# A change to a kernel

A Trainium2 kernel in raw Bass. Each change is traced through the code before it is run; then its result is given, and at the end why.

## The inputs

From the reference program:

~~~python
kernel_name = 'mk_decoder_preln_d4_seqx_r8_9bbc5f'
~~~

The reference program's inputs, by name, type and shape:

~~~text
x: float32 [8, 128, 128]
ctx_2048: float32 [8, 120, 256]
mask_BxS2_if0: int32 [8, 120]
mask_BxS2_ik0: int32 [8, 120]
L0_attn_W_Q: float32 [128, 128]
L0_attn_W_K: float32 [128, 128]
L0_attn_W_V: float32 [128, 128]
L0_attn_W_O: float32 [128, 128]
L0_xattn_W_in: float32 [128, 128]
L0_xattn_b_in: float32 [128]
L0_xattn_g_res: float32 [128]
L0_xattn_g_init: float32 [256]
L0_ffn_gate_w: float32 [128, 8]
L0_ffn_gate_b: float32 [8]
L0_ffn_w1: float32 [8, 128, 512]
L0_ffn_b1: float32 [8, 512]
L0_ffn_w2: float32 [8, 512, 128]
L0_ffn_b2: float32 [8, 128]
L1_attn_ln1_g: float32 [128]
L1_attn_ln1_b: float32 [128]
L1_attn_ln2_g: float32 [128]
L1_attn_ln2_b: float32 [128]
L1_attn_W1: float32 [128, 512]
L1_attn_b1: float32 [512]
L1_attn_W2: float32 [512, 128]
L1_attn_b2: float32 [128]
L1_xattn_b: float32 [1]
L1_ffn_router_w: float32 [8, 128]
L1_ffn_router_b: float32 [8]
L1_ffn_lang_w: float32 [4, 128]
L1_ffn_lang_b: float32 [4]
L1_ffn_w1: float32 [8, 128, 512]
L1_ffn_b1: float32 [8, 512]
L1_ffn_w2: float32 [8, 512, 128]
L1_ffn_b2: float32 [8, 128]
L2_attn_W_in: float32 [128, 512]
L2_attn_conv_w: float32 [4, 256, 256]
L2_attn_conv_b: float32 [256]
L2_attn_W_x: float32 [256, 96]
L2_attn_W_dt: float32 [64, 256]
L2_attn_b_dt: float32 [256]
L2_attn_A_log: float32 [256, 16]
L2_attn_D: float32 [256]
L2_attn_W_out: float32 [256, 128]
L2_xattn_Wq: float32 [128, 1024]
L2_xattn_Wkv: float32 [256, 2048]
L2_xattn_null_kv: float32 [2, 64]
L2_xattn_Wout: float32 [1024, 128]
L2_xattn_ln_scale: float32 [128]
L2_xattn_ln_bias: float32 [128]
L2_ffn_shared_w1: float32 [256, 128]
L2_ffn_shared_w2: float32 [128, 256]
L2_ffn_expert_w1: float32 [8, 256, 128]
L2_ffn_expert_w2: float32 [8, 128, 256]
L2_ffn_router_w: float32 [8, 128]
L2_ffn_ln_gamma: float32 [128]
L2_ffn_ln_beta: float32 [128]
L3_attn_w_qkv: float32 [128, 384]
L3_attn_w_out: float32 [128, 128]
L3_xattn_W_in: float32 [128, 128]
L3_xattn_b_in: float32 [128]
L3_xattn_g_res: float32 [128]
L3_xattn_g_init: float32 [256]
L3_ffn_Wg: float32 [128, 8]
L3_ffn_bg: float32 [8]
L3_ffn_W1: float32 [8, 128, 512]
L3_ffn_b1: float32 [8, 512]
L3_ffn_W2: float32 [8, 512, 128]
L3_ffn_b2: float32 [8, 128]
~~~

## The kernel

This version passes the check below. Parts that the changes do not touch are left out, as marked.

~~~python
from contextlib import ExitStack
import numpy as np
import concourse.bass as bass
from concourse import mybir
F32 = mybir.dt.float32
F32R = mybir.dt.float32r
BF16 = mybir.dt.bfloat16
I32 = mybir.dt.int32
U16 = mybir.dt.uint16
ACT = mybir.ActivationFunctionType
ALU = mybir.AluOpType
AX = mybir.AxisListType
P = 128
B, S, D = 8, 128, 128
TOK = B * S
M, CTX = 120, 256
LN_EPS = 1e-5
HALF = 512
DEPOOL_EPS = 0.001
NEG = -1e30
# ... lines 21 to 23 left out
        self.sem, self.total = sem, 0
# ... lines 25 to 30 left out
        self.sem, self.base = sem, base
    def upto(self, n):
        return self.sem, n + self.base
class Chain:
    def __init__(self, eng, sem):
        self.eng, self.sem, self.base, self.n = eng, sem, 0, 0
        self.i, self.per = None, 0
    def step(self, ins):
        ins.then_inc(self.sem, 1)
        self.n += 1
    def settle(self):
        if self.i is None:
            if self.base + self.n:
                self.eng.wait_ge(self.sem, self.base + self.n)
        else:
            self.eng.wait_ge(self.sem, self.i * self.per + (self.base + self.n))
    def link(self, ins):
        self.step(ins)
        self.settle()
# ... lines 50 to 54 left out
def strided(flat, n, step, width):
    return bass.AP(tensor=flat.tensor, offset=flat.offset, ap=[flat.ap[0], [step, n], [1, width]])
def bcast(ap, axis, n):
    new = ap.unsqueeze(axis)
# ... lines 59 to 61 left out
class Norm:
    def __init__(self, k, src=None, again=False, eps=LN_EPS):
# ... lines 64 to 67 left out
    def vector(self, dve):
        k = self.k
        k.dchain.settle()
        if self.again:
            total = dve.tensor_scalar(k.var_eps[:, :], k.mv[:, :, 1], 1.0 + self.eps, self.eps ** 2, ALU.mult, ALU.add)
# ... lines 73 to 76 left out
        for b in range(B):
            dve.tensor_scalar(k.xn[:, b, :], self.src[:, b, :], k.mv[:, b, 0:1], k.rstd[:, b:b + 1],
                              ALU.subtract, ALU.mult).then_inc(self.xn_ready.sem, 1)
# ... lines 80 to 84 left out
def token_stats(k, dve, src, bs):
    for b in bs:
        k.dchain.step(dve.bn_stats(k.bn[:, b, :], src[:, b, :]))
    k.dchain.settle()
    for b in bs:
        k.dchain.step(dve.bn_aggr(k.mv[:, b, :], k.bn[:, b, :]))
# ... lines 91 to 108 left out
class Attention:
    UNITS = 4
    def __init__(self, k, norm, turn, kind, setup=None):
        self.k, self.norm, self.turn, self.kind = k, norm, turn, kind
        self.setup = setup
# ... lines 114 to 119 left out
        self.v = k.ctx.rearrange("t (b n) -> t b n", b=B)[:, :, P:CTX] if kind == "context" else k.v_tok if self.proj else k.xn
        self.q_all = k.q_all if self.proj else k.xnT
# ... lines 122 to 144 left out
    def each(self, eng, step, aside=None):
        step(0, 0)
        with eng.Fori(0, B // 2 - 1) as i:
            step(i, 1)
            step(i + 1, 0)
        if aside:
            aside(eng)
        step(B // 2 - 1, 1)
# ... lines 153 to 155 left out
    def tensor(self, pe):
# ... lines 157 to 159 left out
        if self.setup:
            self.setup.tensor_counts(pe)
            k.arrived(pe, "masks")
# ... lines 163 to 175 left out
        def aside(pe):
            pe.wait_ge(*self.p_ready.upto(4 * B))
            self.setup.tensor_second(pe)
        self.each(pe, sequence, aside if self.setup else None)
        self.out(pe, B // 2, 0)
    def project(self, pe):
# ... lines 182 to 189 left out
        if self.setup:
            self.setup.tensor_index(pe)
# ... lines 192 to 202 left out
    def scores(self, pe, i, p, u):
# ... lines 204 to 211 left out
        if self.kind == "context":
            pe.matmul(out, k.ones, bcast(k.key_row[:, bass.ts(b, M)], 1, self.per), start=True, stop=False)
# ... lines 214 to 253 left out
    def vector(self, dve):
        k, c = self.k, self.k.dchain
        if self.proj:
            self.keys(dve)
        if self.kind == "rope":
            self.setup.vector_counts(dve)
        else:
# ... lines 261 to 264 left out
            self.query_key_parts(dve, c, 0, 0)
            self.key_blocks(dve, 0, 0)
# ... lines 267 to 278 left out
        if self.setup:
            self.setup.vector_second(dve)
# ... lines 281 to 298 left out
    def keys(self, dve):
# ... lines 300 to 307 left out
        for h in range(2):
            for j in range(2):
# ... lines 310 to 312 left out
                k.dchain.step(dve.tensor_tensor(four(k.terms[h][:, q]), four(k.ps[:, 4 * h + 2 * j, :]),
                                                bcast(k.cosT, 1, 4), ALU.mult))
                dve.tensor_tensor(four(k.terms[h][:, r]), four(k.ps[:, 4 * h + 2 * j + 1, :]),
                                  bcast(k.sinT, 1, 4), ALU.mult).then_inc(self.turned_qk.sem, 1)
    def maxima(self, dve, i, p, u):
        k, c = self.k, self.k.dchain
# ... lines 319 to 322 left out
        dve.tensor_scalar(k.nmx[p][:, hs], k.mx[p][:, hs], -self.scale, None, ALU.mult)\
            .then_inc(self.max_ready.sem, 1)
    def turned_weights(self, dve, i, p, u):
        k = self.k
        b = 2 * i + p
        dve.wait_ge(*self.pt_done.upto(4 * b + u + 1))
        dve.wait_ge(*self.av_even.upto(2 * b + u // 2))
        n = self.per * P
        dve.tensor_copy(k.pT[0][0:self.T, :, :].rearrange("t h q -> t (h q)")[:, 0:n],
                        k.ps[0:self.T, PT0, 0:n]).then_inc(self.ptv_ready.sem, 1)
    def sums(self, dve, i, p, u):
        k, c = self.k, self.k.dchain
        dve.wait_ge(*self.p_ready.upto(4 * (2 * i + p) + u + 1))
        hs = slice(u * self.per, (u + 1) * self.per)
        c.link(dve.tensor_reduce(k.total[p][:, hs], k.p[p][:, hs, 0:self.T], AX.X, ALU.add))
        dve.reciprocal(k.rec[p][:, hs], k.total[p][:, hs]).then_inc(self.rec_ready.sem, 1)
    def residual(self, dve, i, p):
        k = self.k
        b = 2 * i + p
        base, dst = (k.xn, k.r) if self.kind == "self" else (k.x, k.x)
        dve.wait_ge(*self.y_done.upto(b))
        dve.tensor_tensor(dst[:, b - 1, :], base[:, b - 1, :], k.ps[:, MB, 0:P], ALU.add).then_inc(self.res_done.sem, 1)
    def pool(self, pool):
        k, c = self.k, self.k.pchain
        pool.wait_ge(*self.turn.xT_ready.upto(1))
        for p in range(2):
            c.step(pool.memset(k.v_block[p][:, 0:self.H, :], 0.0))
        if self.kind == "rope":
            pool.wait_ge(*self.turn.xT_ready.upto(2))
            for h in range(2):
                for j, dst in enumerate((k.q_all, k.k_all)):
                    pool.wait_ge(*self.turned_qk.upto(2 * h + j + 1))
# ... lines 355 to 364 stand in the diff
        self.query_key_parts(pool, c, 0, 1)
        self.key_blocks(pool, 0, 1)
        if self.proj:
            pool.wait_ge(*self.v_ready.upto(2))
        self.values_of(pool, 0, 0)
        def sequence(i, p, keys=True, values=True):
            self.normalise(pool, i, p, 0)
            if keys:
                self.query_key_parts(pool, c, i + 1, p)
            self.normalise(pool, i, p, 1)
            if keys:
                self.key_blocks(pool, i + 1, p)
            self.normalise(pool, i, p, 2)
            if values:
                self.values_of(pool, *((i, 1) if p == 0 else (i + 1, 0)))
            self.normalise(pool, i, p, 3)
        sequence(0, 0)
        with pool.Fori(0, B // 2 - 2) as i:
            c.enter(i, 2 * 2 * (1 if self.k_all is self.q_all else 2))
            sequence(i, 1)
            sequence(i + 1, 0)
        c.leave(B // 2 - 2)
        sequence(B // 2 - 2, 1)
        for p in range(2):
            sequence(B // 2 - 1, p, keys=False, values=p == 0)
    def query_key_parts(self, eng, c, i, p):
        k = self.k
        b = 2 * i + p
        eng.wait_ge(*self.s_done.upto(0 if isinstance(b, int) and b == 0 else 8 * i + (4 * p - 4)))
        self.parts(eng, c, i, p, self.q_all, P, k.q_high[p], k.q_low[p])
        if self.k_all is not self.q_all:
            self.parts(eng, c, i, p, self.k_all, self.T, k.k_high, k.k_low)
    def key_blocks(self, eng, i, p):
        k = self.k
        hm = k.head_of4 if self.per == 4 else k.head_of2
        high, low = (k.q_high[p], k.q_low[p]) if self.k_all is self.q_all else (k.k_high[:, 0:self.T], k.k_low[:, 0:self.T])
        for part, block in ((high, k.kb_high[p]), (low, k.kb_low[p])):
            t = eng.tensor_tensor(block[:, 0:self.per, 0:self.T], bcast(part.bitcast(F32), 1, self.per),
                                   bcast(hm, 2, self.T), ALU.mult)
        t.then_inc(self.kv_ready.sem, 1)
# ... lines 405 to 415 left out
    def normalise(self, pool, i, p, u):
# ... lines 417 to 420 left out
        pool.tensor_tensor(w, w, bcast(k.rec[p][:, hs], 2, self.T), ALU.mult).then_inc(self.pn_ready.sem, 1)
    def scalar(self, act):
        if self.proj:
            self.values(act)
        if self.setup:
            self.setup.scalar_index(act)
        if self.kind == "packed":
            self.queries(act)
        if self.setup:
            self.setup.scalar_counts(act)
# ... lines 431 to 440 left out
        self.each(act, sequence, self.setup.scalar_second if self.setup else None)
# ... lines 442 to 447 left out
    def queries(self, act):
        k = self.k
        for h in range(2):
            act.wait_ge(*self.qk_done.upto(2 * h + 1))
            act.activation(k.q_all[:, h * HALF:(h + 1) * HALF], k.ps[:, 2 * h, :], ACT.Copy).then_inc(self.q_ready.sem, 1)
# ... lines 453 to 477 left out
class Experts:
# ... lines 479 to 556 left out
    def biases(self, pe):
# ... lines 558 to 561 left out
        k.arrived(pe, "b2")
# ... lines 563 to 645 left out
    def vector(self, dve, stats=True, between=None):
        k, c = self.k, self.k.dchain
# ... lines 648 to 688 left out
    def split(self, dve, v, high, low, at):
        cols = slice(at, at + HALF)
        self.k.dchain.link(dve.tensor_copy(high[:, cols], v[:, cols]))
# ... lines 692 to 696 left out
    def add(self, dve, i, p, h, acc):
# ... lines 698 to 701 left out
        if p == "shared" or self.kind == "dense":
            ins = dve.tensor_tensor(acc[:, 4 * h:4 * h + 4, :], acc[:, 4 * h:4 * h + 4, :],
                                    k.ps[:, 4 + h, :].rearrange("s (b d) -> s b d", d=D), ALU.add)
        else:
            for j in range(4):
                t = 4 * h + j
                ins = dve.scalar_tensor_tensor(acc[:, t, :], k.ps[:, 4 + h, j * P:(j + 1) * P],
                                               k.w[:, bass.ds(2 * i + (8 * t + p), 1)], acc[:, t, :],
                                               ALU.mult, ALU.add)
        ins.then_inc(self.acc_done.sem, 1)
    def route(self, dve):
        k, c = self.k, self.k.dchain
# ... lines 714 to 720 left out
        if self.kind == "gate":
# ... lines 722 to 725 left out
            dve.tensor_tensor(W, W, L, ALU.mult).then_inc(self.w_ready.sem, 1)
            dve.wait_ge(*self.w_ready.upto(1))
            return
        if self.kind == "gelu":
# ... lines 730 to 736 left out
            c.link(dve.tensor_tensor(k.lp[:, :, 0:4], G4, bcast(k.peak[:, :], 2, 4), ALU.mult))
            c.link(dve.tensor_tensor(G4, k.lp[:, :, 0:4], k.lp[:, :, 1:5], ALU.add))
            for half in range(2):
                v = k.logit[:, :, 4 * half:4 * half + 4]
                c.link(dve.scalar_tensor_tensor(v, G4, 0.1, v, ALU.mult, ALU.add))
# ... lines 742 to 745 left out
        c.step(dve.tensor_tensor(k.more[:, :, :, :], other, mine, ALU.is_gt))
        c.link(dve.tensor_tensor(k.same[:, :, :, :], other, mine, ALU.is_equal))
        c.link(dve.tensor_tensor(k.same[:, :, :, :], k.same[:, :, :, :], bcast(k.lower, 1, B), ALU.mult))
# ... lines 749 to 759 left out
        if self.kind == "gelu":
            c.link(dve.tensor_tensor(L, L, W, ALU.mult))
        c.link(dve.tensor_reduce(k.peak[:, :], L, AX.X, ALU.add))
        c.link(dve.reciprocal(k.peak[:, :], k.peak[:, :]))
        if self.kind == "gelu":
            dve.tensor_tensor(W, L, bcast(k.peak[:, :], 2, 8), ALU.mult).then_inc(self.w_ready.sem, 1)
            dve.wait_ge(*self.w_ready.upto(1))
        else:
            c.link(dve.tensor_tensor(W, W, bcast(k.peak[:, :], 2, 8), ALU.mult))
class Depool:
    def __init__(self, k, norm, turn, w_inT, setup=None):
        self.k, self.norm, self.turn, self.w_inT, self.setup = k, norm, turn, w_inT, setup
        self.y_done = k.sig["dp_y_done"].take(2)
    def tensor(self, pe):
        k = self.k
        for h in range(2):
            if self.setup:
                for b in range(4 * h, 4 * h + 4):
                    self.setup.pick(pe, h, b, k.patches0)
# ... lines 779 to 789 left out
    def vector(self, dve):
        k = self.k
        for h in range(2):
            dve.wait_ge(*self.y_done.upto(h + 1))
            k.dchain.link(dve.tensor_tensor(k.x[:, 4 * h:4 * h + 4, :], k.x[:, 4 * h:4 * h + 4, :],
                                            k.ps[:, h, :].rearrange("s (b d) -> s b d", d=D), ALU.add))
            token_stats(k, dve, k.x, range(4 * h, 4 * h + 4))
class AfterNorm:
    def __init__(self, k, gain, bias, eps=LN_EPS):
# ... lines 799 to 808 left out
    def vector(self, dve):
        k, c = self.k, self.k.dchain
        c.settle()
        dve.tensor_scalar(k.var_eps[:, :], k.mv[:, :, 1], self.eps, None, ALU.add).then_inc(self.var_ready.sem, 1)
        for b in range(B):
            c.step(dve.scalar_tensor_tensor(k.xn[:, b, :], k.r[:, b, :], k.mv[:, b, 0:1], self.gain, ALU.subtract, ALU.mult))
        dve.wait_ge(*self.rstd_ready.upto(1))
        dve.wait_ge(*self.bias_in.upto(1))
        c.settle()
        for b in range(B):
            c.step(dve.scalar_tensor_tensor(k.x[:, b, :], k.xn[:, b, :], k.rstd[:, b:b + 1], k.x[:, b, :], ALU.mult, ALU.add))
        c.settle()
        token_stats(k, dve, k.x, range(B))
class DenseStart:
# ... lines 823 to 825 left out
    def pool(self, pool):
        k = self.k
        pool.wait_ge(*self.norm.xn_ready.upto(B))
        k.pchain.link(pool.tensor_tensor(k.r[:, :, :], k.xn[:, :, :], bcast(k.ln1_g, 1, B), ALU.mult))
# ... lines 830 to 833 left out
class Mamba:
# ... lines 835 to 867 left out
    def tensor(self, pe, beside):
        k = self.k
        pe.wait_ge(*self.turn.xT_ready.upto(2))
        k.arrived(pe, "mamba")
        k.arrived(pe, "selectors")
# ... lines 873 to 943 left out
    def scalar(self, act):
# ... lines 945 to 966 left out
        k.arrived(act, "mamba")
        act.activation(k.a_exp[:, :, :], k.a_log[:, :, :], ACT.Exp).then_inc(self.a_exp.sem, 1)
        for c in range(2):
            act.wait_ge(*self.z_ready.upto(c + 1))
            k.achain.step(act.activation(k.sp[:, c, :], k.sp[:, c, :], ACT.Exp))
# ... lines 972 to 974 left out
        k.achain.settle()
# ... lines 976 to 996 left out
    def vector(self, dve):
        k, c_ = self.k, self.k.dchain
        dve.wait_ge(*self.a_exp.upto(1))
        c_.step(dve.tensor_scalar(k.a_neg[:, :], k.a_exp[:, :, :].rearrange("p c n -> p (c n)"), -1.0, None, ALU.mult))
        for c in range(2):
# ... lines 1002 to 1005 left out
            dve.scalar_tensor_tensor(k.sp[:, c, :], k.delta[:, c, :], -1.0, k.delta[:, c, :], ALU.mult, ALU.min)\
# ... lines 1007 to 1010 left out
        c_.step(dve.tensor_copy(k.bc3[32:64, :], k.rest[32:64, :]))
# ... lines 1012 to 1014 left out
        for c in range(2):
# ... lines 1016 to 1018 left out
            dve.tensor_tensor(k.du[:, c, :], k.delta[:, c, :], k.u[:, c, :], ALU.mult).then_inc(self.du_ready.sem, 1)
        dve.wait_ge(*self.du_ready.upto(2))
        for c in range(2):
            c_.step(dve.memset(k.dA[c][:, :, 0:1], 0.0))
            c_.step(dve.memset(self.last_of(c), 0.0))
        c_.settle()
        dve.sem_inc(self.started.sem, 1)
        dve.wait_ge(*self.started.upto(1))
        with dve.Fori(0, self.N) as n:
            for c in range(2):
                dve.wait_ge(*self.b_done.upto(n + 1))
                dve.wait_ge(*self.scanned[c].upto(n))
                dve.tensor_tensor(k.dbu[c][:, :], k.ps[:, 0:2, :].rearrange("p a n -> p (a n)"), k.du[:, c, :],
                                  ALU.mult).then_inc(self.dbu_done.sem, 1)
# ... lines 1033 to 1035 left out
                dve.tensor_tensor_scan(k.s[c][:, :], k.dA[c][:, :, :].rearrange("p b t -> p (b t)"), k.dbu[c][:, :],
                                       0.0, ALU.mult, ALU.add).then_inc(self.scanned[c].sem, 1)
        for c in range(2):
# ... lines 1039 to 1042 left out
            c_.link(dve.tensor_scalar(k.s_last[:, c, :], k.s_last[:, c, :], k.cols[:, j:j + 1], None, ALU.mult))
# ... lines 1044 to 1047 left out
            dve.tensor_tensor(k.yg[:, c, :], k.yg[:, c, :], k.gate[:, c, :], ALU.mult).then_inc(self.yg_ready.sem, 1)
# ... lines 1049 to 1053 left out
    def pool(self, pool):
        k = self.k
        pool.wait_ge(*self.turn.xT_ready.upto(2))
        k.arrived(pool, "mamba")
# ... lines 1058 to 1062 left out
        with pool.Fori(0, self.N // 2) as i:
            for q in range(2):
                n = 2 * i + q
                for c in range(2):
# ... lines 1067 to 1069 left out
                    pool.tensor_tensor(k.sC[c][:, :], k.s[c][:, :], k.cb[q][:, :], ALU.mult)\
                        .then_inc(self.sc_ready[c].sem, 1)
class WideCross:
# ... lines 1073 to 1103 left out
    def pool(self, pool):
        k = self.k
        pool.wait_ge(*self.turn.xT_ready.upto(2))
        k.arrived(pool, "null_k")
# ... lines 1108 to 1121 left out
    def normalise(self, pool, n, u):
# ... lines 1123 to 1125 left out
        pool.tensor_tensor(w, w, bcast(k.rec[0][:, 4 * u:4 * u + 4], 2, self.T), ALU.mult).then_inc(self.pn_ready.sem, 1)
    def tensor(self, pe):
# ... lines 1128 to 1135 left out
        k.arrived(pe, "null_v")
        with pe.Fori(0, B - 1) as b:
# ... lines 1138 to 1142 left out
            self.keys(pe, b + 1, 0)
# ... lines 1144 to 1149 left out
            self.keys(pe, b + 1, 1)
# ... lines 1151 to 1167 left out
    def first_keys(self, pe, h):
        k = self.k
        k.arrived(pe, "wide_cross")
# ... lines 1171 to 1184 left out
    def keys(self, pe, n, h):
# ... lines 1186 to 1247 left out
    def vector(self, dve):
        k, c = self.k, self.k.dchain
# ... lines 1250 to 1285 left out
    def maxima(self, dve, n, u):
# ... lines 1287 to 1290 left out
        k.dchain.link(dve.tensor_reduce(k.mx[0][:, hs], src, AX.X, ALU.max))
        dve.tensor_scalar(k.nmx[0][:, hs], k.mx[0][:, hs], -0.125, None, ALU.mult).then_inc(self.max_ready.sem, 1)
    def sums(self, dve, n, u):
# ... lines 1294 to 1296 left out
        k.dchain.link(dve.tensor_reduce(k.total[0][:, hs], k.p[0][:, hs, 0:self.T], AX.X, ALU.add))
# ... lines 1298 to 1370 left out
LOADS = {"x": 1, "first": 1, "l0": 6, "lens": 1, "rows": len(ROWS), "routers": 3, "gates": 2, "pool_consts": 1,
         "lower": 1, "masks": 1, "selectors": 1, "ctx": 1, "keys": 2, "wide": len(WIDE) + 4, "b2": 24, "bit": 11, "l3": 2, "mamba": 6, "null_k": 2,
         "wide_cross": 3, "null_v": 1}
def constants():
# ... lines 1375 to 1388 left out
    causal = np.where(off >= 0, 0.0, NEG)
    band = np.where(np.abs(off) <= 32, 0.0, NEG)
# ... lines 1391 to 1395 left out
class Setup:
    def __init__(self, k):
# ... lines 1398 to 1417 left out
        self.ms_ready = t("ms_ready", 1)
# ... lines 1419 to 1422 left out
        self.keyrow = t("keyrow", 1)
    def tensor_first(self, pe):
        k = self.k
        k.arrived(pe, "first")
        k.arrived(pe, "l0")
# ... lines 1428 to 1432 left out
    def tensor_index(self, pe):
        k = self.k
        pe.wait_ge(*self.idx_ready.upto(1))
        pe.transpose(k.ps[0:M, 1, 0:B], k.idx[0:B, :], k.ident[0:B, 0:B]).then_inc(self.idx_turned.sem, 1)
        pe.wait_ge(*self.idxT_ready.upto(1))
        pe.wait_ge(*self.flipped.upto(1))
    def scalar_first(self, act):
        k = self.k
        for j in range(2):
            act.wait_ge(*self.w_turned.upto(j + 1))
            n = 4 - 2 * j
            act.activation(k.wT[:, 4 * j:4 * j + n, :].rearrange("p j e -> p (j e)"), k.ps[:, PT0 + j, 0:n * P],
                           ACT.Copy).then_inc(self.w_ready.sem, 1)
    def scalar_index(self, act):
        k = self.k
        act.wait_ge(*self.idx_turned.upto(1))
        act.activation(k.idxT[0:M, :], k.ps[0:M, 1, 0:B], ACT.Copy).then_inc(self.idxT_ready.sem, 1)
    def vector_first(self, dve):
        k, c = self.k, self.k.dchain
        dve.wait_ge(*self.w_ready.upto(1))
        for j in range(2):
            src = k.wT[:, j, :].rearrange("p (h j) -> p h j", j=8)
            dst = k.w_flip[:, j, :].rearrange("p (h j) -> p h j", j=8)
            c.step(dve.tensor_scalar(dst[:, :, 0:4], src[:, :, 4:8], -1.0, None, ALU.mult))
            t = dve.tensor_copy(dst[:, :, 4:8], src[:, :, 0:4])
            c.step(t) if j == 0 else t.then_inc(self.flipped.sem, 1)
        k.arrived(dve, "lens")
        c.link(dve.tensor_copy(k.lens[:, :], k.lens_i[:, :]))
        c.link(dve.tensor_tensor_scan(k.cum[:, :], k.ones[0:B, 0:M], k.lens[:, :], 0.0, ALU.mult, ALU.add))
# ... lines 1462 to 1472 stand in the diff
        pe.transpose(k.ps[:, 0, 0:NROWS], k.rows[0:NROWS, :], k.ident[0:NROWS, 0:NROWS]).then_inc(self.small_turned.sem, 1)
        k.arrived(pe, "routers")
        pe.transpose(k.ps[:, 6, 0:20], k.router_rows[0:20, :], k.ident[0:20, 0:20]).then_inc(self.small_turned.sem, 1)
        pe.wait_ge(*self.edges_ready.upto(1))
        for b in range(B):
            m = pe.matmul(k.ps[:, 2, 2 * b:2 * b + 1], k.edges[0:M, b, :], k.ones[0:M, 0:1], start=True, stop=True)
        m.then_inc(self.count_done.sem, 1)
        k.arrived(pe, "pool_consts")
        pe.wait_ge(*self.edge_ready.upto(1))
        pe.matmul(k.ps[:, 3, 0:B], k.upto_here, k.edge[:, :], start=True, stop=True).then_inc(self.plug_done.sem, 1)
        pe.wait_ge(*self.small_ready.upto(2))
        pe.wait_ge(*self.plug_ready.upto(1))
    def scalar_counts(self, act):
        k = self.k
        act.wait_ge(*self.small_turned.upto(1))
        act.activation(k.cols[:, :], k.ps[:, 0, 0:NROWS], ACT.Copy).then_inc(self.small_ready.sem, 1)
        act.wait_ge(*self.small_turned.upto(2))
        act.activation(k.routerT[:, :], k.ps[:, 6, 0:20], ACT.Copy).then_inc(self.small_ready.sem, 1)
    def vector_counts(self, dve):
        k, c = self.k, self.k.dchain
        k.arrived(dve, "pool_consts")
        dve.wait_ge(*self.idxT_ready.upto(1))
# ... lines 1495 to 1513 stand in the diff
        dve.wait_ge(*self.plug_ready.upto(1))
        for b in range(B):
            t = dve.tensor_scalar(k.pick[:, b, :], k.iota[:, 0:M], k.plug[:, b:b + 1], None, ALU.is_equal)
        t.then_inc(self.pick_ready.sem, 1)
    def pool_counts(self, pool):
        k, c = self.k, self.k.pchain
        pool.wait_ge(*self.ms_ready.upto(1))
        c.link(pool.tensor_tensor(k.ctx_ms[0:M, :], k.ctx_ms[0:M, :], bcast(k.minus_half[0:M, 0], 1, B), ALU.pow))
        pool.tensor_tensor(k.ctx_n[0:M, :, :], k.ctx[0:M, :].rearrange("p (b c) -> p b c", c=CTX)[:, :, 0:D],
                           bcast(k.ctx_ms[0:M, :], 2, D), ALU.mult).then_inc(self.ctxn_ready.sem, 1)
    def tensor_second(self, pe):
        k = self.k
        k.arrived(pe, "ctx")
        for b in range(B):
            for c in range(2):
                j = 2 * b + c
                if j >= 8 and j % 4 == 0:
                    pe.wait_ge(*self.ctxT_ready.upto(j // 4 - 1))
                t = pe.transpose(k.ps[:, j // 4 % 2, j % 4 * P:j % 4 * P + M],
                                 k.ctx[0:M, b * CTX + c * P:b * CTX + (c + 1) * P], k.ident[0:M, 0:M])
                if j % 4 == 3:
                    t.then_inc(self.ctx_turned.sem, 1)
        pe.wait_ge(*self.pick_ready.upto(1))
        for b in range(B):
            t = pe.transpose(k.ps[0:M, 2 + b // 4, b % 4 * P:(b % 4 + 1) * P], k.pick[:, b, :], k.ident)
            if b % 4 == 3:
                t.then_inc(self.pick_turned.sem, 1)
        pe.wait_ge(*self.ctxn_ready.upto(1))
# ... lines 1542 to 1557 left out
        k = self.k
        for j in range(4):
            act.wait_ge(*self.ctx_turned.upto(j + 1))
            src = k.ps[:, j % 2, :].rearrange("p (b c t) -> p c b t", b=2, c=2)[:, :, :, 0:M]
            dst = k.ctxT[:, :, 2 * j * M:2 * (j + 1) * M].rearrange("p c (b t) -> p c b t", t=M)
            for c in range(2):
                t = act.activation(dst[:, c], src[:, c], ACT.Copy)
            t.then_inc(self.ctxT_ready.sem, 1)
        for h in range(2):
            act.wait_ge(*self.pick_turned.upto(h + 1))
            act.activation(k.pickT[0:M, h * HALF:(h + 1) * HALF], k.ps[0:M, 2 + h, :], ACT.Copy)\
                .then_inc(self.pickT_ready.sem, 1)
        for h in range(2):
            act.wait_ge(*self.pooled_done.upto(h + 1))
            act.activation(k.pooled3[:, 4 * h:4 * h + 4, :].rearrange("p b d -> p (b d)"), k.ps[:, 2 + h, :], ACT.Copy)\
                .then_inc(k.pooled_ready.sem, 1)
    def vector_second(self, dve):
        k, c = self.k, self.k.dchain
        k.arrived(dve, "wide")
        four = lambda v: v[0:M].rearrange("p (b d) -> p b d", d=D)
        for h in range(2):
            q = slice(h * HALF, (h + 1) * HALF)
            dve.wait_ge(*self.spread_done.upto(h + 1))
            for dst, g in ((k.patches0, "g_init0"), (k.patches3, "g_init3")):
                c.step(dve.tensor_tensor(four(dst[:, q]), four(k.ps[:, h, :]), bcast(k.wide[g][0:M], 1, 4), ALU.mult))
        c.settle()
        for dst, bias in ((k.patches0, "b_in0"), (k.patches3, "b_in3")):
            t = dve.tensor_tensor(four(dst), four(dst), bcast(k.wide[bias][0:M], 1, B), ALU.add)
            if bias == "b_in0":
# ... lines 1587 to 1592 stand in the diff
        t = lambda name, n: k.sig["bw_" + name].take(n)
        self.scale_ready = t("scale_ready", 1)
        self.rounded = t("rounded", 1)
        self.turned = t("turned", 9)
        self.in_sbuf = t("in_sbuf", 9)
    def vector(self, dve):
        k, c = self.k, self.k.dchain
        k.arrived(dve, "bit")
        for j, (raw, n, width) in enumerate(((k.bit_raw1, 18, P), (k.bit_raw2, 9, 2 * P))):
            sc = k.bit_scale[:, 18 * j:18 * j + n]
            c.link(dve.tensor_reduce(sc, raw[:, :, :], AX.X, ALU.add, apply_absolute_value=True))
            c.link(dve.tensor_scalar(sc, sc, 1.0 / width, 1e-5, ALU.mult, ALU.max))
        c.step(dve.tensor_scalar(k.bit_half[:, :], k.bit_scale[:, :], 0.5, None, ALU.mult))
        dve.tensor_scalar(k.bit_mhalf[:, :], k.bit_scale[:, :], -0.5, None, ALU.mult).then_inc(self.scale_ready.sem, 1)
    def pool(self, pool):
        k, c = self.k, self.k.pchain
        pool.wait_ge(*self.scale_ready.upto(1))
        for j, (raw, n, width) in enumerate(((k.bit_raw1, 18, P), (k.bit_raw2, 9, 2 * P))):
            for t in range(n):
                q = slice(18 * j + t, 18 * j + t + 1)
                scale, times = (k.bit_scale[:, q], ALU.mult) if j else (1.0, ALU.mult)
                c.step(pool.tensor_scalar(k.bit_up[:, 0:width], raw[:, t, :], k.bit_half[:, q], scale, ALU.is_gt, times))
                c.link(pool.tensor_scalar(k.bit_down[:, 0:width], raw[:, t, :], k.bit_mhalf[:, q], scale, ALU.is_lt, times))
                last = pool.tensor_tensor(raw[:, t, :], k.bit_up[:, 0:width], k.bit_down[:, 0:width], ALU.subtract)
                if j == 1 and t == n - 1:
                    last.then_inc(self.rounded.sem, 1)
                else:
                    c.link(last)
    def tensor(self, pe):
# ... lines 1622 to 1657 left out
class Kit:
    def arrived(self, eng, group):
        eng.wait_ge(self.loads[group], 16 * LOADS[group])
# ... lines 1661 to 1686 left out
def decoder(nc, a, out):
    ctx = ExitStack()
    with ctx:
        k = Kit()
        k.sig = {n: Signal(ctx.enter_context(nc.semaphore(n))) for n in SIGNALS}
        k.loads = {n: ctx.enter_context(nc.semaphore("ld_" + n)) for n in LOADS}
        k.ring_loaded = [Signal(ctx.enter_context(nc.semaphore(f"ring_loaded{p}"))) for p in range(2)]
        k.signs_copied = [Signal(ctx.enter_context(nc.semaphore(f"signs_copied{p}"))) for p in range(2)]
        preset = ctx.enter_context(nc.semaphore("preset"))
        stored = ctx.enter_context(nc.semaphore("stored"))
        chains = [ctx.enter_context(nc.semaphore(n)) for n in ("vector_chain", "scalar_chain", "pool_chain")]
# ... lines 1698 to 1701 left out
        keep = Arena(ctx.enter_context(nc.sbuf_tensor("keep", [P, KEEP_WORDS], F32)))
        work = Arena(ctx.enter_context(nc.sbuf_tensor("work", [P, WORK_WORDS], F32)))
        k.ps = ctx.enter_context(nc.psum_tensor("banks", [P, 8, HALF], F32))
# ... lines 1705 to 1714 left out
        k.mv, k.bn = keep.take(B, 2), keep.take(B, 6)
# ... lines 1716 to 1734 left out
        k.ctx, k.ctxT = keep.take(B * CTX), keep.take(2, B * M)
        k.pooled_raw = keep.take(B, D)
        k.key_row, k.key_b, k.null_k = keep.take(B * M), keep.take(1), keep.take(1)
# ... lines 1738 to 1746 left out
        at = keep.at
        k.bit_raw1, k.bit_raw2 = keep.take(18, P), keep.take(9, 2 * P)
        keep.rewind(at)
        k.wq, k.wkv, k.wout = keep.take(8 * P), keep.take(2, 2048), keep.take(8, D)
        rounded = Arena(ctx.enter_context(nc.sbuf_tensor("rounded", [P, ROUNDED_WORDS], F32R)))
        k.bit_w1T, parts = rounded.take(9 * 256), rounded.take(4 * HALF)
        k.signs = [rounded.take(2 * P) for _ in range(2)]
        rounded.rewind(0)
        k.q_high, k.q_low = ([rounded.take(P) for _ in range(2)] for _ in range(2))
        k.kb_high, k.kb_low = ([rounded.take(4, P) for _ in range(2)] for _ in range(2))
        k.k_high, k.k_low = (rounded.take(P) for _ in range(2))
        k.w1_high, k.w1_low = ([parts[:, (2 * j + p) * HALF:(2 * j + p + 1) * HALF] for p in range(2)] for j in range(2))
        k.x_parts, k.bit_x_parts = ([v[:, j * TOK:(j + 1) * TOK] for j in range(2)] for v in (k.bit_w1T, parts))
        k.p = [work.take(16, P) for _ in range(2)]
        k.pT = [work.take(4, P) for _ in range(2)]
        k.mx, k.nmx = ([work.take(16) for _ in range(2)] for _ in range(2))
        k.total, k.rec = ([work.take(16) for _ in range(2)] for _ in range(2))
        at = work.at
        k.terms = [v.rearrange("p h t -> p (h t)") for v in k.p]
        k.q_all, k.k_all, k.v_tok = work.take(TOK), work.take(TOK), work.take(B, D)
        k.oT = work.take(P)
        late = work.take(3 * P)
        k.upto_here, k.iota, k.filter = (late[:, j * P:(j + 1) * P] for j in range(3))
        k.idxT, k.edge, k.plug = work.take(B), work.take(B), work.take(B)
        k.ctx_mv, k.ctx_ms = work.take(B, 2), work.take(B)
        k.w_raw = k.terms[0][:, TOK:TOK + 6 * P].rearrange("p (a b) -> p a b", a=6)
        k.rows, k.router_rows = k.pT[1][:, 0, :], k.pT[1][:, 1, :]
        k.w_flip = k.pT[0][:, 0:2, :]
        k.l0_qk = [k.wT[:, 0, :], k.w_flip[:, 0, :], k.wT[:, 1, :], k.w_flip[:, 1, :]]
        k.edges = k.xn
        k.lens, k.cum, k.idx, lens = (k.k_all[0:B, j * M:(j + 1) * M] for j in range(4))
        k.lens_i, k.key_mask = lens.bitcast(I32), k.q_all[0:1, 0:B * M].bitcast(I32)
        k.pick = k.pooled_raw.rearrange("p b t -> p (b t)")[:, 0:B * M].rearrange("p (b t) -> p b t", b=B)
        k.ctx_n, k.patches3 = k.r, k.r.rearrange("p b d -> p (b d)")
        k.pickT, k.patches0 = k.terms[0][:, 0:TOK], k.terms[0][:, TOK:2 * TOK]
        k.pooled3 = k.pooled_raw
        after_attention = work.at
        k.v_block = [work.take(16, P) for _ in range(2)]
        work.rewind(after_attention)
        k.hT = [work.take(4, HALF) for _ in range(2)]
        work.rewind(0)
        k.more, k.same, k.rank, k.wT_route = work.take(B, 8, 8), work.take(B, 8, 8), work.take(B, 8), work.take(P)
        k.bit_up, k.bit_down = work.take(2 * P), work.take(2 * P)
        work.rewind(at)
        k.cT, k.qT, k.woT = work.take(2, M), work.take(8, P), work.take(8, P)
        work.rewind(0)
        k.gate, k.u = work.take(2, TOK), work.take(2, TOK)
        k.delta, k.du, k_sC = work.take(2, TOK), work.take(2, TOK), work.take(2, TOK)
        at = work.at
        k.sp, s2 = work.take(2, TOK), work.take(2, TOK)
        end = work.at
        work.rewind(at)
        k.kT, k.wv = work.take(8, M + 1), work.take(16 * 64)
        work.rewind(at)
        k.upad = work.take(2, 8, 131)
        work.rewind(end)
        k.bc3 = work.take(TOK, dtype=BF16)[0:96, :]
        k.dA = [k.u[:, c, :].rearrange("p (b t) -> p b t", t=S) for c in range(2)]
        k.yg, k.dbu = k.du, [k.sp[:, c, :] for c in range(2)]
        k.s, k.sC = [s2[:, c, :] for c in range(2)], [k_sC[:, c, :] for c in range(2)]
        k.dlT, k.rest = s2[0:64, 0, :], s2[0:96, 1, :]
        k.cb = [k.xnT, k.r[:, :, :].rearrange("p b d -> p (b d)")]
        k.zeros = k.cb[1][:, 0:HALF]
        k.s_lasts = k.w1[0][:, 0:2 * 17 * B].rearrange("p (c n b) -> p c n b", c=2, b=B)
        k.wT_small = k.wT_route[0:64, :]
        setup = Setup(k)
# ... lines 1813 to 1815 left out
        l0_attn = Attention(k, n0, t0, "rope", setup)
        n1 = Norm(k, again=True)
        t1 = Turn(k, n1)
        l0_cross = Depool(k, n1, t1, k.wT[:, 4, :], setup)
# ... lines 1820 to 1858 left out
                eng.sem_inc(k.sig[signal].sem, n)
        block = ctx.enter_context(nc.Block())
        @block.sync
        def _(sp):
            issued = dict.fromkeys(LOADS, 0)
            def load(group, dst, src):
                sp.dma_start(dst, src).then_inc(k.loads[group], 16)
                issued[group] += 1
            def on_all(v):
                return bcast(v, 0, P)
            load("x", k.x, a["x"].rearrange("b s d -> s b d"))
            load("first", early, a["early"])
            for j, name in enumerate(("L0_attn_W_Q", "L0_attn_W_K", "L0_attn_W_V", "L0_attn_W_O", "L0_xattn_W_in",
                                      "L3_xattn_W_in")):
                load("l0", k.w_raw[:, j, :], a[name])
            load("lens", k.lens_i, a["mask_BxS2_if0"])
            row = lambda name, v, n: load("rows", k.rows[COL[name]:COL[name] + n, :], v)
            for name, v in (("relu_b1", "L0_ffn_b1"), ("gelu_b1", "L1_ffn_b1"), ("gate_b1", "L3_ffn_b1")):
                row(name, a[v].rearrange("e (c p) -> (e c) p", p=P), 32)
            for name, v, n in (("dense_b1", "L1_attn_b1", 4), ("g_res0", "L0_xattn_g_res", 1),
                               ("g_res3", "L3_xattn_g_res", 1), ("gamma", "L2_ffn_ln_gamma", 1),
                               ("beta", "L2_ffn_ln_beta", 1), ("conv_b", "L2_attn_conv_b", 2),
                               ("b_dt", "L2_attn_b_dt", 2), ("ssm_d", "L2_attn_D", 2),
                               ("ln1_g", "L1_attn_ln1_g", 1), ("ln1_b", "L1_attn_ln1_b", 1)):
                row(name, a[v].rearrange("(c p) -> c p", p=P), n)
            load("routers", k.router_rows[0:8, :], a["L1_ffn_router_w"])
            load("routers", k.router_rows[8:12, :], a["L1_ffn_lang_w"])
            load("routers", k.router_rows[12:20, :], a["L2_ffn_router_w"])
            load("pool_consts", late, a["late"][:, 0:3 * P])
            load("lower", lower, a["late"][:, 3 * P:3 * P + 64])
            load("masks", halves.bitcast(U16)[:, 0:3 * P], a["halves"][:, 0:3 * P])
            load("ctx", k.ctx[0:M, :].rearrange("s (b c) -> s b c", c=CTX), a["ctx_2048"].rearrange("b s c -> s b c"))
            load("keys", k.key_mask, a["mask_BxS2_ik0"].rearrange("b s -> (b s)").unsqueeze(0))
            load("keys", k.key_b[0:1, :], a["L1_xattn_b"].unsqueeze(0))
            load("gates", gates[:, 0, :], a["L0_ffn_gate_w"])
            load("gates", gates[:, 1, :], a["L3_ffn_Wg"])
            for at, n, name in ((0, 8, "L0_ffn_gate_b"), (8, 8, "L1_ffn_router_b"), (16, 8, "L3_ffn_bg"),
                                (24, 4, "L1_ffn_lang_b")):
                load("wide", bias[:, at:at + n], on_all(a[name]))
            for name, v in (("ln1_g", "L1_attn_ln1_g"), ("ln1_b", "L1_attn_ln1_b"), ("ln2_g", "L1_attn_ln2_g"),
                            ("ln2_b", "L1_attn_ln2_b"), ("dense_b2", "L1_attn_b2"), ("b_in0", "L0_xattn_b_in"),
                            ("b_in3", "L3_xattn_b_in"), ("g_init0", "L0_xattn_g_init"), ("g_init3", "L3_xattn_g_init"),
                            ("ln_scale", "L2_xattn_ln_scale"), ("ln_bias", "L2_xattn_ln_bias")):
                load("wide", k.wide[name], on_all(a[v][0:D]))
            sp.wait_ge(preset, PRESETS)
            for j, name in enumerate(("L0_ffn_b2", "L1_ffn_b2", "L3_ffn_b2")):
                for t in range(B):
                    load("b2", blocks[8 * t:8 * t + 8, j, t * D:(t + 1) * D], a[name])
            load("bit", k.bit_raw1[:, 0:2, :], a["L2_ffn_shared_w1"].rearrange("(c p) d -> p c d", p=P))
            for e in range(8):
                load("bit", k.bit_raw1[:, 2 + 2 * e:4 + 2 * e, :],
                     a["L2_ffn_expert_w1"][e].rearrange("(c p) d -> p c d", p=P))
            load("bit", k.bit_raw2[:, 0, :], a["L2_ffn_shared_w2"])
            load("bit", k.bit_raw2[:, 1:9, :], a["L2_ffn_expert_w2"].rearrange("e d f -> d e f"))
            load("selectors", halves.bitcast(U16)[:, 3 * P:], a["halves"][:, 3 * P:])
            load("l3", l3_qkv, a["L3_attn_w_qkv"])
            load("l3", k.l3_wo, a["L3_attn_w_out"])
            load("mamba", k.mb_win, a["L2_attn_W_in"])
            load("mamba", k.mb_conv, a["L2_attn_conv_w"].rearrange("k (c p) o -> p (k c) o", p=P))
            load("mamba", k.mb_wx, a["L2_attn_W_x"].rearrange("(c p) f -> p c f", p=P))
            load("mamba", k.mb_wdt, a["L2_attn_W_dt"])
            load("mamba", k.mb_wout, a["L2_attn_W_out"].rearrange("(c p) d -> p c d", p=P))
            load("mamba", k.a_log, a["L2_attn_A_log"].rearrange("(c p) n -> p c n", p=P))
            for h in range(2):
                load("null_k", k.null_k[64 * h:64 * h + 64, :], a["L2_xattn_null_kv"][0].unsqueeze(1))
            l0_ffn.sync(sp, a["L0_ffn_w1"], a["L0_ffn_w2"])
            l1_dense.sync(sp, a["L1_attn_W1"], a["L1_attn_W2"])
            l1_ffn.sync(sp, a["L1_ffn_w1"], a["L1_ffn_w2"])
            sp.wait_ge(*bits.in_sbuf.upto(9))
            load("wide_cross", k.wq, a["L2_xattn_Wq"])
            load("wide_cross", k.wkv, a["L2_xattn_Wkv"].rearrange("(e p) f -> p e f", p=P))
            load("wide_cross", k.wout, a["L2_xattn_Wout"].rearrange("(c p) d -> p c d", p=P))
            l2_cross.sync(sp, a["L2_xattn_null_kv"][1:2])
            issued["null_v"] += 1
            l3_ffn.sync(sp, a["L3_ffn_W1"], a["L3_ffn_W2"])
            for h in range(2):
                sp.wait_ge(*l3_ffn.acc_done.upto(l3_ffn.items - 1 + h))
# ... lines 1936 to 1940 left out
        def _(pe):
            credit(pe, "tensor")
            pe.wait_ge(preset, PRESETS)
            setup.tensor_first(pe)
# ... lines 1945 to 1948 left out
            k.arrived(pe, "gates")
# ... lines 1950 to 1954 left out
            t6.tensor(pe)
            pe.wait_ge(*setup.keyrow.upto(1))
            l1_cross.tensor(pe)
            t7.tensor(pe)
            l1_ffn.tensor(pe)
            bits.tensor(pe)
            t8.tensor(pe)
            l2_mamba.tensor(pe, l2_cross)
            t9.tensor(pe)
            l2_cross.tensor(pe)
            t11.tensor(pe)
            l2_ffn.tensor(pe)
            t12.tensor(pe)
            k.arrived(pe, "l3")
            l3_attn.tensor(pe)
            l3_cross.tensor(pe)
            t14.tensor(pe)
            l3_ffn.tensor(pe)
        @block.vector
        def _(dve):
            k.dchain = Chain(dve, chains[0])
            credit(dve, "vector")
            dve.wait_ge(preset, PRESETS)
            k.arrived(dve, "x")
            token_stats(k, dve, k.x, range(B))
            n0.vector(dve)
            setup.vector_first(dve)
            l0_attn.vector(dve)
# ... lines 1983 to 1988 stand in the diff
            n3.vector(dve)
            l1_attn.vector(dve)
            n4.vector(dve)
            l1_dense.vector(dve, between=l1_start)
            l1_after.vector(dve)
            n6.vector(dve)
            l1_cross.vector(dve)
            n7.vector(dve)
            l1_ffn.vector(dve)
            n8.vector(dve)
            l2_mamba.vector(dve)
            n9.vector(dve)
            l2_cross.vector(dve)
            l2_after.vector(dve)
            n11.vector(dve)
            l2_ffn.vector(dve)
            n12.vector(dve)
            l3_attn.vector(dve)
            n13.vector(dve)
            l3_cross.vector(dve)
            n14.vector(dve)
            l3_ffn.vector(dve, stats=False)
        @block.scalar
        def _(act):
            k.achain = Chain(act, chains[1])
            credit(act, "scalar")
            act.wait_ge(preset, PRESETS)
            setup.scalar_first(act)
            t0.scalar(act)
            l0_attn.scalar(act)
            act.wait_ge(*setup.small_ready.upto(2))
# ... lines 2020 to 2044 left out
        def _(pool):
            k.pchain = Chain(pool, chains[2])
            credit(pool, "pool")
            for v, value in ((k.minus_half, -0.5), (k.ones, 1.0), (k.key_row, 0.0), (bias[:, 28:36], 0.0),
# ... lines 2049 to 2088 left out
~~~

## The check

Each version is built for the chip and then run in the instruction-level simulator with its race detector on. The run must end, and the outputs must be finite and agree with the reference within bounds. A version can fail by a data race, a semaphore race, a deadlock, NaN or inf, wrong values, a read of memory that it has not written, or a refusal by the build. The simulator fills memory that was never written with NaN and refuses most reads of bytes that still belong to an earlier tile.

## Change 1, to the kernel above

~~~diff
--- before.py
+++ after.py
@@ -355,10 +355,12 @@
                     c.step(pool.tensor_tensor(dst[:, h * HALF:(h + 1) * HALF],
                                               k.terms[h][:, 2 * j * HALF:(2 * j + 1) * HALF],
                                               k.terms[h][:, (2 * j + 1) * HALF:(2 * j + 2) * HALF], ALU.add))
+                if h == 0:
+                    c.settle()
+                    self.query_key_parts(pool, c, 0, 0)
+                    self.key_blocks(pool, 0, 0)
         c.settle()
         if self.kind == "rope":
-            self.query_key_parts(pool, c, 0, 0)
-            self.key_blocks(pool, 0, 0)
             self.setup.pool_counts(pool)
         else:
             pool.wait_ge(*self.kv_ready.upto(1))
@@ -1462,11 +1464,16 @@
         c.link(dve.tensor_scalar(k.cum[:, :], k.cum[:, :], -1.0, None, ALU.add))
         c.link(dve.tensor_scalar(k.lens[:, :], k.cum[:, :], 0.0, float(S), ALU.is_lt, ALU.mult))
         dve.tensor_tensor(k.idx[:, :], k.cum[:, :], k.lens[:, :], ALU.add).then_inc(self.idx_ready.sem, 1)
-        k.arrived(dve, "keys")
-        c.link(dve.tensor_copy(k.key_row[0:1, :], k.key_mask[:, :]))
-        c.link(dve.tensor_scalar(k.key_row[0:1, :], k.key_row[0:1, :], -1.0, -NEG, ALU.add, ALU.mult))
-        dve.tensor_scalar(k.key_row[0:1, :], k.key_row[0:1, :], k.key_b[0:1, 0:1], None, ALU.add)\
-            .then_inc(self.keyrow.sem, 1)
+        k.arrived(dve, "ctx")
+        for b in range(B):
+            c.step(dve.bn_stats(k.bn[0:M, b, :], k.ctx[0:M, b * CTX:(b + 1) * CTX]))
+        c.settle()
+        for b in range(B):
+            c.step(dve.bn_aggr(k.ctx_mv[0:M, b, :], k.bn[0:M, b, :]))
+        c.settle()
+        c.link(dve.tensor_tensor(k.ctx_ms[0:M, :], k.ctx_mv[0:M, :, 0], k.ctx_mv[0:M, :, 0], ALU.mult))
+        dve.scalar_tensor_tensor(k.ctx_ms[0:M, :], k.ctx_ms[0:M, :], LN_EPS, k.ctx_mv[0:M, :, 1], ALU.add, ALU.add)\
+            .then_inc(self.ms_ready.sem, 1)
     def tensor_counts(self, pe):
         k = self.k
         k.arrived(pe, "rows")
@@ -1495,19 +1502,9 @@
         for b in range(B):
             t = dve.tensor_scalar(k.edges[0:M, b, :], k.iota[0:M, :], k.idxT[0:M, b:b + 1], None, ALU.is_equal)
         t.then_inc(self.edges_ready.sem, 1)
-        k.arrived(dve, "ctx")
-        for b in range(B):
-            c.step(dve.bn_stats(k.bn[0:M, b, :], k.ctx[0:M, b * CTX:(b + 1) * CTX]))
-        c.settle()
-        for b in range(B):
-            c.step(dve.bn_aggr(k.ctx_mv[0:M, b, :], k.bn[0:M, b, :]))
         dve.wait_ge(*self.count_done.upto(1))
         dve.tensor_scalar(k.edge[:, :], k.ps[:, 2, 0:2 * B].rearrange("p (b o) -> p b o", o=2)[:, :, 0], 1.0, None, ALU.min)\
             .then_inc(self.edge_ready.sem, 1)
-        c.settle()
-        c.link(dve.tensor_tensor(k.ctx_ms[0:M, :], k.ctx_mv[0:M, :, 0], k.ctx_mv[0:M, :, 0], ALU.mult))
-        dve.scalar_tensor_tensor(k.ctx_ms[0:M, :], k.ctx_ms[0:M, :], LN_EPS, k.ctx_mv[0:M, :, 1], ALU.add, ALU.add)\
-            .then_inc(self.ms_ready.sem, 1)
         dve.wait_ge(*self.plug_done.upto(1))
         c.link(dve.tensor_scalar(k.plug[:, :], k.ps[:, 3, 0:B], -1.0, 0.0, ALU.add, ALU.max))
         dve.tensor_scalar(k.plug[:, :], k.plug[:, :], float(M - 1), None, ALU.min).then_inc(self.plug_ready.sem, 1)
@@ -1587,6 +1584,13 @@
                 c.step(t)
             else:
                 t.then_inc(self.spread_ready.sem, 1)
+    def vector_mask(self, dve):
+        k, c = self.k, self.k.dchain
+        k.arrived(dve, "keys")
+        c.link(dve.tensor_copy(k.key_row[0:1, :], k.key_mask[:, :]))
+        c.link(dve.tensor_scalar(k.key_row[0:1, :], k.key_row[0:1, :], -1.0, -NEG, ALU.add, ALU.mult))
+        dve.tensor_scalar(k.key_row[0:1, :], k.key_row[0:1, :], k.key_b[0:1, 0:1], None, ALU.add)\
+            .then_inc(self.keyrow.sem, 1)
 class BitWeights:
     def __init__(self, k):
         self.k = k
@@ -1983,6 +1987,7 @@
             n1.vector(dve)
             l0_cross.vector(dve)
             n2.vector(dve)
+            setup.vector_mask(dve)
             k.arrived(dve, "wide")
             k.arrived(dve, "lower")
             l0_ffn.vector(dve, between=bits)
~~~

### Trace

1. Hunks in order.
 - Hunk 1: Pool's first `query_key_parts`/`key_blocks` (0,0) move into the `h` loop, after h=0, behind a `c.settle()`. Touches q_all, k_all, q_high[0], k_high, kb_*[0], `kv_ready`.
 - Hunk 2: in `vector_first` the key-mask block is removed and the ctx statistics added. Touches bn, ctx_mv, ctx_ms, `ms_ready`.
 - Hunk 3: those statistics leave `vector_counts`.
 - Hunk 4: new `vector_mask`, with the wait on "keys", three writes of key_row and `keyrow`.
 - Hunk 5: `vector_mask` is called after `n2.vector(dve)`.

2. Hunk 1: does the first block need columns that h=1 supplies? For i=0, p=0, b=0, `parts` is given width P of q_all and T of k_all; for rope that is block 0, within columns 0..511. h=0 writes `dst[:, 0:512]` for both dst. The `c.settle()` waits for both adds to complete. The `s_done` wait is `upto(0)`. The body of `parts` is left out. The rest of the loop writes columns 512..1023, disjoint from what was read. `kv_ready` is still incremented once here, before the (0,1) call. This closes.

3. Hunk 1, cycle: does anything in the (0,0) block wait for work behind h=1? Its printed waits are `s_done.upto(0)` and its own chain. DVE `keys` feeds `turned_qk` and awaits nothing from `kv_ready` in the printed lines. No cycle appears.

4. Hunks 2 and 3: bn was read last by `bn_aggr` in `token_stats`; `n0.vector` starts with `k.dchain.settle()`, which waits on those before `setup.vector_first`. The new `bn_stats` on [0:M] thus overwrites bn after its reads ended. `k.arrived(dve, "ctx")` now precedes the read of k.ctx. Then settle, eight `bn_aggr`, settle, `c.link` of the square, and the `scalar_tensor_tensor` increments `ms_ready` to 1, which `pool_counts` awaits. ctx_mv and ctx_ms have their own words after plug in the work arena. Ordered throughout.

5. The removed block carried one wait: `k.arrived(dve, "keys")`, for two DMAs, value 32. Where does the first one land? `k.key_mask = ... k.q_all[0:1, 0:B * M].bitcast(I32)`: partition 0, words 0..959 of q_all. So the bytes are shared with the rotary query output.

6. Before the change: DVE waited for "keys" at 32 and linked the copy out of key_mask, then ran `l0_attn.vector`, whose `keys` increments `turned_qk`. Pool waits `turned_qk.upto(1)` before its first write to `q_all[:, 0:512]`. The DMA's landing and the copy thus both preceded Pool's write.

7. After the change: what orders the keys DMA before Pool's write? Pool's printed waits are `xT_ready.upto(1)`, `xT_ready.upto(2)` and `turned_qk`. Behind `turned_qk`, DVE has waited on "x", "lens", "ctx" and engine signals, none being "keys".
 - Does the "ctx" wait cover it? `load("ctx", ...)` is issued before `load("keys", ...)` on the same queue, and it has its own semaphore, 16 for ctx. The later DMA may even be unissued when ctx completes. The Trainium skill, on DMA, says that DMAs through one engine are not ordered and that the completion semaphore is the ordering available.
 - PE's printed `arrived` waits up to here are "first" and "l0", with "masks" and "ctx" among the later ones; some PE and DVE lines are left out, but no printed one names "keys" before `vector_mask`.
 So the DMA's write of words 0..959 on partition 0 and Pool's writes `q_all[:, 0:512]` and `q_all[:, 512:1024]` touch the same bytes with no ordering edge. The same DMA is also unordered with the reads of q_all in `parts` for b=0. The suspicion is confirmed.

8. Value check of the moved read. `vector_mask` runs after l0_attn, where q_all holds rotated queries. Even if the DMA landed early, `dve.tensor_copy(k.key_row[0:1, :], k.key_mask[:, :])` would interpret fp32 query bits as int32: large integers, minus one, times 1e30, instead of 0 or -1e30. key_row enters the context scores through `pe.matmul(out, k.ones, bcast(k.key_row...))`. The mask is lost in layer 1, so outputs would be wrong or non-finite.

9. `keyrow` itself: one increment, awaited by PE before `l1_cross.tensor`; `vector_mask` precedes it on DVE without needing PE's layer 1. No hang from it.

10. Weighing: the missing edge between the keys DMA and Pool's q_all writes exists on every schedule and is met in layer 0, so a race report is expected first. The clobbered mask, equally certain, shows up only later. Forecast: a data race on q_all/key_mask, wrong values second.

Verdict before the run: it fails with a data race (chance of passing: 3 in 100).

### Result

The version failed with a data race.

~~~text
RaceCondition: Single-core race (core 0)
WRITE(work) without proper synchronization with prior op WRITE(work) that updates ld_keys to 16, but this WRITE only waited on ld_keys >= 0. The prior op is SDMA packets on HWDGE queue of SP (qSPDynamicHW) engines 0 (#29 on engine 0).
Prior Instruction I-81 :  SP DMACopy out=[dt.int32@work_set+5248:[[14848, 1], [1, 960]]] in=[dt.int32@in_mask_BxS2_ik0_dram_set:[[960, 1], [1, 960]]] queue=qSPDynamicHW mode=Copy oob_is_err=True cce_op=AluOpType.bypass single_packet=False ant_dge_precooked=True  update:S[ld_keys]+=16
Current Instruction I-8913 :  PL TensorTensor wait:S[at_turned_qk]>=1 out=[dt.float32@work_set+5248:[[14848, 128], [1, 512]]] in=[dt.float32@work_set:[[14848, 128], [1, 512]], dt.float32@work_set+512:[[14848, 128], [1, 512]]] op=AluOpType.add  update:S[pool_chain]++1
~~~

## Trying a fix

Step 7 found it: I-81 is the `load("keys", k.key_mask, ...)` DMA, 960 words at 5248; I-8913 is Pool's `q_all[:, 0:512]` add, with `turned_qk` at 1 and `ld_keys` at 0. The removed wait and copy can go back before `turned_qk`; copying to `key_row` also cures step 8.

~~~diff
--- before.py
+++ after.py
@@ -1475,4 +1475,6 @@
         dve.scalar_tensor_tensor(k.ctx_ms[0:M, :], k.ctx_ms[0:M, :], LN_EPS, k.ctx_mv[0:M, :, 1], ALU.add, ALU.add)\
             .then_inc(self.ms_ready.sem, 1)
+        k.arrived(dve, "keys")
+        c.link(dve.tensor_copy(k.key_row[0:1, :], k.key_mask[:, :]))
     def tensor_counts(self, pe):
         k = self.k
@@ -1587,6 +1589,4 @@
     def vector_mask(self, dve):
         k, c = self.k, self.k.dchain
-        k.arrived(dve, "keys")
-        c.link(dve.tensor_copy(k.key_row[0:1, :], k.key_mask[:, :]))
         c.link(dve.tensor_scalar(k.key_row[0:1, :], k.key_row[0:1, :], -1.0, -NEG, ALU.add, ALU.mult))
         dve.tensor_scalar(k.key_row[0:1, :], k.key_row[0:1, :], k.key_b[0:1, 0:1], None, ALU.add)\
~~~

DVE again waits for both loads and finishes the copy before `keys` can raise `turned_qk`, so Pool's writes follow the DMA and its reader. The two scaling steps stay late and read only `key_row` and `key_b`. Remaining risks are a left-out alias of `key_b`, and the earlier `kv_ready`, which no longer implies that DVE has read the second half's PSUM banks; the waits inside `tensor_counts` likely cover that. Chance of passing: 84 in 100.

The patched version passed the check.

The run confirms that the wait and copy, back before `turned_qk`, cure the fault; it was not run on a chip. What is given up is that part of the deferral: DVE again waits for "keys" and copies before layer 0's attention. The two scaling steps stay late. A "keys" wait in Pool alone would not mend it, because the late copy would still read queries. The waits that the forecast leans on are printed: in `tensor_counts` PE awaits `edges_ready` and `plug_ready`, which DVE raises after its `keys`. Where PE awaits `kv_ready` is in left-out lines.

## Why change 1 failed

The deciding rule, from the Trainium skill on DMA, is that the full completion semaphore is what shows the data landed. Before the change, `vector_first` held both the wait for it and the linked copy, ahead of the DVE increments that Pool awaits. A chip would be harmed (not run): a late DMA overwrites queries, and an early one loses the mask before it is copied.

The trace in hindsight. The forecast of the race was right. One claim is false: step 10 calls the clobbered mask "equally certain", but the mask is lost only if the DMA lands before Pool's writes are over; a DMA that lands after them leaves the mask whole and overwrites queries instead. Step 7 decided it. It admitted left-out DVE and PE lines, and the message's "only waited on ld_keys >= 0" settles that none supplied the order. Steps 2 and 3 rested partly on the left-out body of `parts`. Step 8's clobbered mask was not reached by a run; the patched version avoids it, since its copy is finished before Pool may write, and `vector_mask` there works on `k.key_row` and `k.key_b` alone.

To carry over. When a wait and the read behind it are moved later, check whether the bytes that the DMA fills are aliased under another name, and whether a writer of that name relied on the wait and the read at their old place.
